# A change to a kernel

A Trainium2 kernel in Tile for eight cores. Each change is traced through the code before it is run; then its result is given, and at the end why.

## The inputs

From the reference program:

~~~python
kernel_name = 'mk_sandwich_d1_jaxref_r8_5be1b3'
~~~

The reference program's inputs, by name, type and shape, before any split over the cores:

~~~text
L0_attn_hidden_states: bfloat16 [2, 2048, 256]
L0_attn_ln_w: bfloat16 [256]
L0_attn_ln_b: bfloat16 [256]
L0_attn_W_in: bfloat16 [256, 1288]
L0_attn_dt_bias: bfloat16 [8]
L0_attn_A_log: bfloat16 [8]
L0_attn_D: bfloat16 [8]
L0_attn_norm_w: bfloat16 [512]
L0_attn_W_out: bfloat16 [512, 256]
L0_attn_fc1_w: bfloat16 [256, 1024]
L0_attn_fc1_b: bfloat16 [1024]
L0_attn_fc2_w: bfloat16 [1024, 256]
L0_attn_fc2_b: bfloat16 [256]
L0_ffn_gate_w: bfloat16 [8, 256]
L0_ffn_w1: bfloat16 [8, 176, 256]
L0_ffn_w2: bfloat16 [8, 176, 256]
L0_ffn_w3: bfloat16 [8, 256, 176]
L0_ffn_sw1: bfloat16 [352, 256]
L0_ffn_sw2: bfloat16 [352, 256]
L0_ffn_sw3: bfloat16 [256, 352]
~~~

## The kernel

This version passes the check below.

~~~python
import numpy as np
import ml_dtypes
import concourse.bass as bass
import concourse.tile as tile
from concourse import mybir
F32 = mybir.dt.float32
BF = mybir.dt.bfloat16
U32 = mybir.dt.uint32
ALU = mybir.AluOpType
ACT = mybir.ActivationFunctionType
AX = mybir.AxisListType
GROUPS = [list(range(8))]
EPS = 1e-5
A8 = ("core_a", "core_b", "hbm")
def input_shard_spec():
    return {
        "L0_attn_hidden_states": ("core_a", ("core_b", "hbm"), None),
        "L0_ffn_w1": (A8, None, None),
        "L0_ffn_w2": (A8, None, None),
        "L0_ffn_w3": (None, A8, None),
        "L0_ffn_sw1": (A8, None),
        "L0_ffn_sw2": (A8, None),
        "L0_ffn_sw3": (A8, None),
    }
def _consts():
    k = np.arange(128)
    ident = np.eye(128)
    ones = np.ones((128, 128))
    maskneg = np.where(k[:, None] > k[None, :], -30000.0, 0.0)
    sel_c = np.zeros((128, 8))
    sel_n = np.zeros((128, 8))
    for r in range(24):
        sel_c[r, r % 8] = 1.0
        sel_n[24 + r, r % 8] = 1.0
    sel_e = np.zeros((128, 4, 2, 64))
    for i in range(4):
        for gg in range(2):
            sel_e[:, i, gg, :] = sel_c[:, gg * 4 + i][:, None]
    cb = np.concatenate([ident, ones, sel_c, sel_n, sel_e.reshape(128, 512), maskneg], axis=1).astype(ml_dtypes.bfloat16)
    tri_u = (k[:, None] <= k[None, :]).astype(np.float32)
    tri_s = (k[:, None] > k[None, :]).astype(np.float32)
    cf = np.concatenate([tri_u, tri_s, np.ones((128, 128), np.float32)], axis=1).astype(np.float32)
    tab = np.zeros((8, 128, 6), np.float32)
    for me in range(8):
        for j in range(3):
            tab[me, :, j] = 1.0 if j < me % 4 else 0.0
            tab[me, :, 3 + j] = 0.0 if j < me % 4 else 1.0
    return cb, cf, tab
def kernel(tc, ins, outs):
    nc = tc.nc
    g = {k[3:].replace("attn_", "").replace("ffn_", ""): v for k, v in ins.items()}
    out = outs[0]
    cb_np, cf_np, tab_np = _consts()
    cb_d = nc.inline_tensor(cb_np, name="cb_d")
    cf_d = nc.inline_tensor(cf_np, name="cf_d")
    tab_d = nc.inline_tensor(tab_np, name="tab_d")
    ENG = mybir.EngineType
    def mm(o, l, r, start, stop):
        return nc.tensor.matmul(o, lhsT=l, rhs=r, start=start, stop=stop)
    def drain(*gens):
        gens = [(iter(x[0]), x[1]) if isinstance(x, tuple) else (iter(x), 1) for x in gens]
        while gens:
            for x in list(gens):
                for _ in range(x[1]):
                    if next(x[0], "end") == "end":
                        gens.remove(x)
                        break
    V, S, P = nc.vector, nc.scalar, nc.gpsimd
    with tc.sbuf_pool(name="w", bufs=1) as wp, tc.sbuf_pool(name="a", bufs=1) as ap, \
            tc.sbuf_pool(name="r", bufs=3) as rp, tc.psum_pool(name="ps", bufs=6) as pp, \
            tc.psum_pool(name="pacc", bufs=2) as pap, \
            tc.manual_schedule(engines={ENG.PE, ENG.Activation, ENG.DVE, ENG.Pool}):
        def ps(shape, dt=F32):
            return pp.tile(shape, dt, name="ps", tag="ps")
        def acc():
            return pap.tile([128, 2, 256], F32, name="acc", tag="acc")
        S.preload_act_table_set("natural_log_exp_and_others")
        x = ap.tile([128, 4, 256], BF, name="x")
        nc.sync.dma_start(out=x[:], in_=g["hidden_states"].rearrange("b (c p) d -> p (b c) d", p=128))
        cb = wp.tile([128, 912], BF, name="cb")
        nc.scalar.dma_start(out=cb[:], in_=cb_d[:, :])
        wv = g["W_in"].rearrange("(k p) n -> p k n", p=128)
        lnv = wp.tile([4, 128], BF, name="lnv")
        nc.sync.dma_start(out=lnv[0:2, :], in_=g["ln_w"].rearrange("(k p) -> k p", p=128))
        nc.sync.dma_start(out=lnv[2:4, :], in_=g["ln_b"].rearrange("(k p) -> k p", p=128))
        win = wp.tile([128, 2, 776], BF, name="win")
        nc.sync.dma_start(out=win[:], in_=wv[:, :, 512:1288])
        rowt = wp.tile([1, 280], BF, name="rowt")
        nc.sync.dma_start(out=rowt[0:1, 0:8], in_=g["dt_bias"][:].unsqueeze(0))
        nc.sync.dma_start(out=rowt[0:1, 8:16], in_=g["A_log"][:].unsqueeze(0))
        cf = wp.tile([128, 384], F32, name="cf")
        nc.sync.dma_start(out=cf[:], in_=cf_d[:, :])
        w3r = wp.tile([32, 8, 220], BF, name="w3r")
        nc.sync.dma_start(out=w3r[:, :, 0:176], in_=g["w3"].rearrange("e c i -> c e i"))
        nc.sync.dma_start(out=w3r[:, :, 176:220], in_=g["sw3"].rearrange("c (r j) -> c r j", r=8))
        wr = wp.tile([110, 2, 2, 256], BF, name="wr")
        for m, (wn, sn) in enumerate((("w1", "sw1"), ("w2", "sw2"))):
            nc.sync.dma_start(out=wr[:, m, 0, :], in_=g[wn][0, 0:110, :])
            nc.sync.dma_start(out=wr[0:66, m, 1, :], in_=g[wn][0, 110:176, :])
            nc.sync.dma_start(out=wr[66:110, m, 1, :], in_=g[sn][:, :])
        wzr = wp.tile([128, 2, 512], BF, name="wzr")
        nc.sync.dma_start(out=wzr[:], in_=wv[:, :, 0:512])
        nc.sync.dma_start(out=rowt[0:1, 16:24], in_=g["D"][:].unsqueeze(0))
        nc.sync.dma_start(out=rowt[0:1, 24:280], in_=g["fc2_b"][:].unsqueeze(0))
        vec = wp.tile([12, 128], BF, name="vec")
        nc.sync.dma_start(out=vec[0:8, :], in_=g["fc1_b"].rearrange("(k p) -> k p", p=128))
        nw = g["norm_w"].rearrange("(g i p) -> i g p", g=2, i=4)
        nc.sync.dma_start(out=vec[8:12, :].rearrange("i (g p) -> i g p", g=2), in_=nw)
        gwr = wp.tile([8, 256], BF, name="gwr")
        nc.sync.dma_start(out=gwr[:], in_=g["gate_w"][:, :])
        fc1 = wp.tile([128, 2, 1024], BF, name="fc1")
        nc.sync.dma_start(out=fc1[:], in_=g["fc1_w"].rearrange("(k p) n -> p k n", p=128))
        tab = wp.tile([128, 6], F32, name="tab")
        pid = nc.sync.partition_id()
        nc.sync.dma_start(out=tab[:], in_=tab_d[bass.ds(pid, 1), :, :].rearrange("o p f -> p (o f)"))
        fc2 = wp.tile([128, 8, 256], BF, name="fc2")
        nc.sync.dma_start(out=fc2[:], in_=g["fc2_w"].rearrange("(k p) n -> p k n", p=128))
        wo = wp.tile([128, 4, 256], BF, name="wo")
        for gg in range(2):
            nc.sync.dma_start(out=wo[64 * gg:64 * gg + 64, :, :],
                              in_=g["W_out"].rearrange("(g i p) n -> g p i n", g=2, i=4)[gg])
        ident = cb[:, 0:128]
        ones_bf = cb[:, 128:256]
        sel_c = cb[:, 256:264]
        sel_n = cb[:, 264:272]
        sel_e = cb[:, 272:784].rearrange("p (i q) -> p i q", i=4)
        maskneg = cb[:, 784:912]
        tri_u, tri_s, ones_f = cf[:, 0:128], cf[:, 128:256], cf[:, 256:384]
        wm = wp.tile([128, 512], BF, name="wm")
        V.memset(wm[:], 0.0)
        wps0 = ps([128, 512])
        for _ in range(9):
            mm(wps0[:], wm[:, 0:128], wm[:], True, True)
        epst = wp.tile([128, 2], F32, name="epst")
        P.memset(epst[:, 0:1], EPS)
        P.memset(epst[:, 1:2], EPS * EPS)
        mhalf = wp.tile([128, 2], F32, name="mhalf")
        P.memset(mhalf[:], -0.5)
        spl = ap.tile([128, 4, 128], BF, name="spl")
        P.memset(spl[:], 0.0)
        btz = ap.tile([128, 2, 512], BF, name="btz")
        V.memset(btz[:], 0.0)
        wsend = wp.tile([128, 16, 88], BF, name="wsend")
        P.memset(wsend[:, 12:16, :], 0.0)
        w3p = wp.tile([32, 14, 8, 16], BF, name="w3p")
        P.memset(w3p[:, 13], 0.0)
        iot = wp.tile([128, 8], F32, name="iot")
        P.iota(iot[:], pattern=[[1, 8]], base=0, channel_multiplier=0, allow_small_or_imprecise_dtypes=True)
        sbd = ap.tile([128, 4, 4, 128], BF, name="sbd")
        P.memset(sbd[:], 0.0)
        lcw = ap.tile([128, 3, 4], F32, name="lcw")
        P.memset(lcw[:], 1.0)
        def pw(dst):
            P.tensor_tensor(out=dst, in0=dst, in1=mhalf[:, 0:dst.shape[-1]], op=ALU.pow)
        vpid = V.partition_id()
        base = (vpid // 4) * 4
        st = ap.tile([128, 4, 6], F32, name="st0")
        mv = ap.tile([128, 4, 2], F32, name="mv0")
        rs = ap.tile([128, 4, 3], F32, name="rs0")
        xh = ap.tile([128, 4, 256], BF, name="xh")
        hsT = ap.tile([128, 2, 512], BF, name="hsT")
        vps = ps([128, 16], BF)
        nc.tensor.transpose(vps[:, 0:4], lnv[:], cb[0:4, 0:4])
        vecs = wp.tile([128, 16], F32, name="vecs")
        for a in range(2):
            cs = slice(2 * a, 2 * a + 2)
            for c in (2 * a, 2 * a + 1):
                V.bn_stats(out=st[:, c, :], in_=x[:, c, :])
            for c in (2 * a, 2 * a + 1):
                V.bn_aggr(out=mv[:, c, :], in_=st[:, c, :])
            S.activation(out=rs[:, cs, 1], in_=mv[:, cs, 1], func=ACT.Ln, scale=1.0 + EPS, bias=epst[:, 1:2])
            S.activation(out=rs[:, cs, 1], in_=rs[:, cs, 1], func=ACT.Exp, scale=-0.5)
        V.tensor_copy(out=vecs[:, 0:4], in_=vps[:, 0:4])
        tps = [ps([128, 512], BF) for _ in range(2)]
        for a in range(2):
            for c in (2 * a, 2 * a + 1):
                V.tensor_scalar(out=xh[:, c, :], in0=x[:, c, :], scalar1=mv[:, c, 0:1], scalar2=rs[:, c, 1:2],
                                op0=ALU.subtract, op1=ALU.mult)
        for a in range(2):
            for c in (2 * a, 2 * a + 1):
                for k in range(2):
                    nc.tensor.transpose(tps[a][:, k * 256 + (c % 2) * 128:k * 256 + (c % 2) * 128 + 128], xh[:, c, k * 128:(k + 1) * 128], ident)
            ta = slice(a * 256, a * 256 + 256)
            V.tensor_scalar(out=hsT[:, 0, ta], in0=tps[a][:, 0:256], scalar1=vecs[:, 0:1], scalar2=vecs[:, 2:3],
                            op0=ALU.mult, op1=ALU.add)
            V.tensor_scalar(out=hsT[:, 1, ta], in0=tps[a][:, 256:512], scalar1=vecs[:, 1:2], scalar2=vecs[:, 3:4],
                            op0=ALU.mult, op1=ALU.add)
        wc = wp.tile([128, 2, 4, 2, 64], BF, name="wc")
        wz = wp.tile([128, 2, 4, 2, 64], BF, name="wz")
        for k in range(2):
            P.tensor_copy(out=wc[:, k], in_=win[:, k, 256:768].rearrange("p (g i n) -> p i g n", g=2, i=4))
        P.tensor_copy(out=w3p[:, 0:13], in_=w3r[:, :, 0:208].rearrange("c e (b j) -> c b e j", j=16))
        P.tensor_copy(out=w3p[:, 13, :, 0:12], in_=w3r[:, :, 208:220])
        rps = ps([128, 40])
        mm(rps[:, 0:8], ones_bf[0:1, :], rowt[:, 8:16], True, True)
        negA = wp.tile([128, 8], F32, name="negA")
        S.activation(out=negA[:], in_=rps[:, 0:8], func=ACT.Exp)
        S.activation(out=rs[:, :, 0], in_=mv[:, :, 1], func=ACT.Ln, bias=epst[:, 0:1])
        S.activation(out=rs[:, :, 0], in_=rs[:, :, 0], func=ACT.Exp, scale=-0.5)
        s1 = ap.tile([128, 4, 256], F32, name="s1")
        def res0(c):
            P.tensor_scalar(out=s1[:, c, :], in0=x[:, c, :], scalar1=mv[:, c, 0:1], scalar2=rs[:, c, 0:1],
                            op0=ALU.subtract, op1=ALU.mult)
        res0(0)
        res0(1)
        dtps = ps([128, 4, 8])
        mm(dtps[:], ones_bf[0:1, :], rowt[:, 0:8].unsqueeze(1).to_broadcast([1, 4, 8]), True, False)
        for c in range(4):
            for k in range(2):
                mm(dtps[:, c, :], hsT[:, k, c * 128:(c + 1) * 128], win[:, k, 768:776], False, c == 3 and k == 1)
        dts = ap.tile([128, 8, 32], F32, name="dts")
        def d4(i):
            return dts[:, i, :].rearrange("p (c h) -> p c h", c=4)
        xt = ap.tile([128, 4, 256], BF, name="xt")
        dv, dn, du, dw, dl, dd, da, dln = range(8)
        def gen_dt():
            V.tensor_copy(out=d4(dv), in_=dtps[:])
            V.scalar_tensor_tensor(out=dts[:, dn, :], in0=dts[:, dv, :], scalar=-1.0, in1=dts[:, dv, :], op0=ALU.mult, op1=ALU.min)
            S.activation(out=dts[:, du, :], in_=dts[:, dn, :], func=ACT.Exp)
            yield
            S.activation(out=dts[:, dl, :], in_=dts[:, du, :], func=ACT.Ln, bias=1.0)
            V.tensor_scalar(out=dts[:, dw, :], in0=dts[:, du, :], scalar1=1.0, scalar2=-1.0, op0=ALU.add, op1=ALU.add)
            V.tensor_sub(out=dts[:, dw, :], in0=dts[:, du, :], in1=dts[:, dw, :])
            yield
            V.tensor_add(out=dts[:, dw, :], in0=dts[:, dw, :], in1=dts[:, dl, :])
            V.scalar_tensor_tensor(out=dts[:, dd, :], in0=dts[:, dv, :], scalar=0.0, in1=dts[:, dw, :], op0=ALU.max, op1=ALU.add)
            V.scalar_tensor_tensor(out=d4(da), in0=d4(dd), scalar=-1.0, in1=negA[:].unsqueeze(1).to_broadcast([128, 4, 8]), op0=ALU.mult, op1=ALU.mult)
            V.tensor_scalar(out=dts[:, dn, :], in0=dts[:, dd, :], scalar1=2.0 ** -60, scalar2=None, op0=ALU.max)
            V.tensor_scalar(out=dts[:, da, :], in0=dts[:, da, :], scalar1=-110.0, scalar2=None, op0=ALU.max)
            S.activation(out=dts[:, dln, :], in_=dts[:, dn, :], func=ACT.Ln)
            yield
            V.tensor_tensor(out=dts[:, dln, :], in0=dts[:, dln, :], in1=dts[:, dv, :], op=ALU.min)
        CT = ap.tile([128, 4, 512], BF, name="CT")
        def gen_proj():
            for c in range(4):
                tp = ps([128, 256])
                for k in range(2):
                    mm(tp[:], hsT[:, k, c * 128:(c + 1) * 128], win[:, k, 0:256], k == 0, k == 1)
                S.copy(out=xt[:, c, :], in_=tp[:])
                yield
        drain(gen_dt(), gen_proj())
        cps_ = {}
        def ctp(i):
            cps_[i] = ps([128, 512])
            for k in range(2):
                mm(cps_[i][:], wc[:, k, i].rearrange("p g n -> p (g n)"), hsT[:, k, :], k == 0, k == 1)
        def cte(i):
            S.copy(out=CT[:, i, :], in_=cps_[i][:])
        bp = ps([128, 512])
        for k in range(2):
            mm(bp[:], win[:, k, 128:256], hsT[:, k, :], k == 0, k == 1)
        for gg in range(2):
            S.copy(out=btz[64 * gg:64 * gg + 64, gg, :], in_=bp[64 * gg:64 * gg + 64, :])
        ctp(0)
        ctp(1)
        cps = ps([128, 3, 32])
        mm(cps[:, 0, :], tri_u, dts[:, da, :], True, True)
        mm(cps[:, 1, :], tri_s, dts[:, da, :], True, True)
        mm(cps[:, 2, :], ones_f, dts[:, da, :], True, True)
        ctp(2)
        ctp(3)
        wps = ps([128, 4, 220], BF)
        for m in range(2):
            for k in range(2):
                for hh in range(2):
                    nc.tensor.transpose(wps[:, m * 2 + k, hh * 110:hh * 110 + 110], wr[:, m, hh, k * 128:k * 128 + 128],
                                        cb[0:110, 0:110])
        cq = ap.tile([128, 2, 4, 8], F32, name="cq")
        cqf = cq[:].rearrange("p q c h -> p (q c h)")
        wst = ap.tile([128, 32], F32, name="wst")
        V.tensor_tensor(out=wst[:], in0=cps[:, 1, :], in1=dts[:, dln, :], op=ALU.add)
        S.activation(out=wst[:], in_=wst[:], func=ACT.Exp)
        V.tensor_copy(out=cq[:, 0, :, :], in_=cps[:, 0, :].rearrange("p (c h) -> p c h", c=4))
        V.tensor_tensor(out=cq[:, 1, :, :], in0=d4(dln), in1=cps[:, 0, :].rearrange("p (c h) -> p c h", c=4), op=ALU.subtract)
        totg = ap.tile([128, 4, 4], F32, name="totg")
        for gg in range(2):
            V.tensor_copy(out=totg[64 * gg:64 * gg + 64, :, :],
                          in_=cps[64 * gg:64 * gg + 64, 2, :].rearrange("p (c h) -> p c h", c=4)[:, :, gg * 4:gg * 4 + 4])
        edec = ap.tile([128, 4, 4], F32, name="edec")
        S.activation(out=edec[:], in_=totg[:], func=ACT.Exp)
        for i in range(4):
            cte(i)
        msg = ap.tile([128, 260], F32, name="msg")
        spv = spl[:, :, 0:48].rearrange("p c (q j h) -> p j q c h", q=2, j=3)
        rem = ap.tile([128, 2, 4, 8], F32, name="rem")
        V.tensor_copy(out=spv[:, 0], in_=cq[:])
        V.tensor_sub(out=rem[:], in0=cq[:], in1=spv[:, 0])
        V.tensor_sub(out=spv[:, 1], in0=cq[:], in1=spv[:, 0])
        V.tensor_sub(out=spv[:, 2], in0=rem[:], in1=spv[:, 1])
        stp = ps([128, 512], BF)
        for c in range(4):
            nc.tensor.transpose(stp[:, c * 128:(c + 1) * 128], spl[:, c, :], ident)
        T = ap.tile([128, 512], BF, name="T")
        V.tensor_copy(out=T[:], in_=stp[:])
        xw = ap.tile([128, 4, 8, 64], BF, name="xw")
        for c in range(4):
            (V if c == 1 else P).tensor_tensor(
                out=xw[:, c].rearrange("p (g i) q -> p g i q", g=2),
                in0=xt[:, c, 0:128].rearrange("p (g q) -> p g q", g=2).unsqueeze(2).to_broadcast([128, 2, 4, 64]),
                in1=wst[:, c * 8:c * 8 + 8].rearrange("p (g i) -> p g i", g=2).unsqueeze(3).to_broadcast([128, 2, 4, 64]),
                op=ALU.mult)
        epre = ap.tile([128, 4, 4], F32, name="epre")
        V.tensor_copy(out=epre[:, 0, :], in_=edec[:, 0, :])
        for c in range(1, 4):
            V.tensor_mul(out=epre[:, c, :] if c < 3 else msg[:, 256:260], in0=epre[:, c - 1, :], in1=edec[:, c, :])
        TS = ap.tile([128, 3, 4, 64], F32, name="TS")
        tmpS = ap.tile([128, 4, 64], F32, name="tmpS")
        def gen_st():
            for c in range(4):
                sp = ps([128, 4, 64])
                for gg in range(2):
                    mm(sp[64 * gg:64 * gg + 64], xt[:, c, 128 + gg * 64:192 + gg * 64], xw[:, c, gg * 4:gg * 4 + 4, :], True, True)
                dst = TS[:, c] if c < 3 else msg[:, 0:256].rearrange("p (i q) -> p i q", i=4)
                if c == 0:
                    V.tensor_copy(out=dst, in_=sp[:])
                else:
                    V.tensor_tensor(out=dst, in0=tmpS[:], in1=sp[:], op=ALU.add)
                if c < 3:
                    V.tensor_tensor(out=tmpS[:], in0=TS[:, c], in1=edec[:, c + 1, :].unsqueeze(2).to_broadcast([128, 4, 64]), op=ALU.mult)
                yield
        M = ap.tile([128, 4, 2, 512], BF, name="M")
        def gen_M(crange):
            for c in crange:
                tcs = slice(c * 128, c * 128 + 128)
                for gg in range(2):
                    dp = ps([128, 4, 128])
                    mm(dp[:], ident, maskneg.unsqueeze(1).to_broadcast([128, 4, 128]), True, False)
                    mm(dp[:], T[:, tcs], sel_n[:, gg * 4:gg * 4 + 4].unsqueeze(2).to_broadcast([128, 4, 128]), False, False)
                    for i in range(4):
                        mm(dp[:, i, :], sel_c[:, gg * 4 + i:gg * 4 + i + 1].to_broadcast([128, 128]), T[:, tcs], False, i == 3)
                    L = rp.tile([128, 4, 128], BF, name="L")
                    S.activation(out=L[:], in_=dp[:], func=ACT.Exp)
                    gp = ps([128, 4, 128])
                    mm(gp[:], btz[:, gg, tcs], CT[:, :, tcs], True, True)
                    V.tensor_tensor(out=M[:, c, gg, :].rearrange("p (i t) -> p i t", i=4), in0=gp[:], in1=L[:], op=ALU.mult)
                    yield
        CE = ap.tile([128, 4, 512], BF, name="CE")
        def gen_CE():
            for i in range(4):
                ep = ps([128, 512])
                mm(ep[:], sel_e[:, i, :], T[:], True, True)
                E_ = rp.tile([128, 512], BF, name="E_")
                S.activation(out=E_[:], in_=ep[:], func=ACT.Exp)
                V.tensor_tensor(out=CE[:, i, :], in0=CT[:, i, :], in1=E_[:], op=ALU.mult)
                yield
        W = wp.tile([128, 8, 1408], BF, name="W")
        gwT = wp.tile([128, 2, 8], BF, name="gwT")
        Dd = wp.tile([128, 8, 128], BF, name="Dd")
        rowb = wp.tile([128, 264], F32, name="rowb")
        def gen_W():
            wsu = wsend[:, :, 0:56].rearrange("p j (q b) -> p q j b", q=4)
            for q in range(4):
                S.copy(out=wsu[:, q, :, 0:13], in_=wps[:, q, 0:208].rearrange("p (b j) -> p j b", j=16))
                if q % 2:
                    yield
            S.copy(out=wsu[:, :, 0:12, 13], in_=wps[:, :, 208:220])
            w3ps = ps([128, 14, 32], BF)
            for b in range(14):
                nc.tensor.transpose(w3ps[:, b, :], w3p[:, b].rearrange("c e j -> c (e j)"), cb[0:32, 0:32])
            S.copy(out=wsend[:, 0:14, 56:88], in_=w3ps[:])
            yield
            gps = ps([128, 2, 8], BF)
            for k in range(2):
                nc.tensor.transpose(gps[:, k, :], gwr[:, k * 128:k * 128 + 128], cb[0:8, 0:8])
            S.copy(out=gwT[:], in_=gps[:])
            yield
        res0(2)
        res0(3)
        for k in range(2):
            P.tensor_copy(out=wz[:, k], in_=wzr[:, k].rearrange("p (g i n) -> p i g n", g=2, i=4))
        smsg = ap.tile([128, 8, 260], F32, name="smsg")
        prod = ap.tile([128, 3, 4, 64], F32, name="prod")
        Siv = ap.tile([128, 4, 64], F32, name="Si")
        def gen_si():
            eg = smsg[:, bass.ds(base, 3), 256:260]
            gf = ap.tile([128, 3, 4], F32, name="gf")
            u_, v_ = (tab[:, 3 * q:3 * q + 3].unsqueeze(2).to_broadcast([128, 3, 4]) for q in range(2))
            V.tensor_tensor(out=gf[:], in0=eg, in1=u_, op=ALU.mult)
            V.tensor_tensor(out=gf[:], in0=gf[:], in1=v_, op=ALU.add)
            V.tensor_tensor(out=lcw[:, 0], in0=gf[:, 1], in1=gf[:, 2], op=ALU.mult)
            V.tensor_copy(out=lcw[:, 1], in_=gf[:, 2])
            V.tensor_tensor(out=lcw[:], in0=lcw[:], in1=u_, op=ALU.mult)
            V.tensor_tensor(out=prod[:], in0=smsg[:, bass.ds(base, 3), 0:256].rearrange("p j (i q) -> p j i q", i=4),
                            in1=lcw[:].unsqueeze(3).to_broadcast([128, 3, 4, 64]), op=ALU.mult)
            V.tensor_add(out=prod[:, 0], in0=prod[:, 0], in1=prod[:, 1])
            V.tensor_add(out=Siv[:], in0=prod[:, 0], in1=prod[:, 2])
            yield
            for c in range(4):
                eng = V if c < 2 else P
                if c == 0:
                    for gg in range(2):
                        hs_ = slice(64 * gg, 64 * gg + 64)
                        V.tensor_copy(out=sbd[hs_, 0, :, gg * 64:gg * 64 + 64], in_=Siv[hs_])
                else:
                    t2 = rp.tile([128, 4, 64], F32, name="t2")
                    eng.tensor_tensor(out=t2[:], in0=Siv[:], in1=epre[:, c - 1, :].unsqueeze(2).to_broadcast([128, 4, 64]), op=ALU.mult)
                    for gg in range(2):
                        hs_ = slice(64 * gg, 64 * gg + 64)
                        eng.tensor_tensor(out=sbd[hs_, c, :, gg * 64:gg * 64 + 64], in0=t2[hs_], in1=TS[hs_, c - 1], op=ALU.add)
            yield
        gM, gC, gS, gW = gen_M((0, 1)), gen_CE(), gen_st(), gen_W()
        for u in range(4):
            next(gM)
            if u == 0:
                next(gS)
                next(gS)
            elif u < 3:
                next(gS)
            if u == 3:
                next(gC)
                next(gC)
            next(gW, None)
            if u == 1:
                rb = ps([128, 264])
                mm(rb[:], ones_bf[0:1, :], rowt[:, 16:280], True, True)
                V.tensor_copy(out=rowb[:], in_=rb[:])
                vps2 = ps([128, 12], BF)
                nc.tensor.transpose(vps2[:], vec[:], cb[0:12, 0:12])
                V.tensor_copy(out=vecs[:, 4:16], in_=vps2[:])
                for i in range(4):
                    V.tensor_scalar(out=wo[:, i, :], in0=wo[:, i, :], scalar1=vecs[:, 12 + i:13 + i], scalar2=None, op0=ALU.mult)
                P.tensor_tensor(out=Dd[:], in0=ident.unsqueeze(1).to_broadcast([128, 8, 128]),
                                in1=rowb[:, 0:8].unsqueeze(2).to_broadcast([128, 8, 128]), op=ALU.mult)
                P.tensor_tensor(out=s1[:], in0=s1[:], in1=rowb[:, 8:264].unsqueeze(1).to_broadcast([128, 4, 256]), op=ALU.add)
            if u == 2:
                with tc.collective(replica_groups=GROUPS, shared_outs=[smsg[:]], sems=1, stream="st") as cc:
                    (recv,) = cc.sems
                    cc.remote_dma_broadcast_einops(smsg[:], msg[:], remote_sem=recv, repeat="R p f -> S p R f")
                    cc.wait_inc(recv, 16, acquire=[smsg[:]])
        next(gC)
        next(gC)
        drain(gM, gC, gW)
        with tc.collective(replica_groups=GROUPS, shared_outs=[W[:]], sems=1, stream="w") as cc:
            (recv,) = cc.sems
            cc.remote_dma_broadcast_einops(W[:], wsend[:].rearrange("p j f -> p (j f)"), remote_sem=recv, repeat="R p f -> S p R f")
            cc.wait_inc(recv, 16, acquire=[W[:]])
        S.preload_act_table_set("gelu_apprx_tanh_and_others")
        gsi = gen_si()
        zs = ap.tile([128, 4, 512], BF, name="zs")
        def gen_z():
            for i in range(4):
                zp = ps([128, 512])
                for k in range(2):
                    mm(zp[:], wz[:, k, i].rearrange("p g n -> p (g n)"), hsT[:, k, :], k == 0, k == 1)
                th = rp.tile([128, 512], F32, name="th")
                S.activation(out=th[:], in_=zp[:], func=ACT.Tanh, scale=0.5)
                V.scalar_tensor_tensor(out=zs[:, i, :], in0=th[:], scalar=1.0, in1=zp[:], op0=ALU.add, op1=ALU.mult)
                yield
        hT = ap.tile([128, 8, 512], BF, name="hT")
        yg = ap.tile([128, 4, 512], BF, name="yg")
        sq = ap.tile([128, 4, 512], BF, name="sq")
        rq = ap.tile([128, 4], F32, name="rq")
        x1 = ap.tile([128, 4, 256], F32, name="x1")
        mr = ap.tile([128, 4], F32, name="mr")
        mr2 = ap.tile([128, 4], F32, name="mr2")
        xn1 = ap.tile([128, 4, 256], BF, name="xn1")
        xT = ap.tile([128, 2, 512], BF, name="xT")
        st_ = [ap.tile([128, 4, 6], F32, name=f"st{n}") for n in (1, 2, 3)]
        mv_ = [ap.tile([128, 4, 2], F32, name=f"mv{n}") for n in (1, 2, 3)]
        r_ = [ap.tile([128, 4], F32, name=f"r{n}") for n in (1, 2, 3)]
        cB = ap.tile([128, 512], BF, name="cB")
        def half(t):
            return slice(t * 256, t * 256 + 256), range(2 * t, 2 * t + 2), slice(2 * t, 2 * t + 2)
        def gen_fc1(t):
            ts, cr, cs = half(t)
            for j in range(8):
                hp = ps([128, 256])
                for k in range(2):
                    mm(hp[:], fc1[:, k, j * 128:j * 128 + 128], hsT[:, k, ts], k == 0, k == 1)
                S.activation(out=hT[:, j, ts], in_=hp[:], func=ACT.Gelu_apprx_tanh, bias=vecs[:, 4 + j:5 + j])
                yield
        def gen_fc2(t):
            ts, cr, cs = half(t)
            macc = acc()
            for j in range(8):
                for c in range(2):
                    mm(macc[:, c, :], hT[:, j, t * 256 + c * 128:t * 256 + c * 128 + 128], fc2[:, j, :], j == 0 and c == 0, j == 7 and c == 1)
                if j % 2:
                    yield
            V.tensor_tensor(out=s1[:, cs, :], in0=s1[:, cs, :], in1=macc[:], op=ALU.add)
        yps = {}
        def y_mm(t):
            ts, cr, cs = half(t)
            for c in cr:
                tcs = slice(c * 128, c * 128 + 128)
                yps[c] = ps([128, 4, 128])
                for i in range(4):
                    mm(yps[c][:, i, :], sbd[:, c, i, :], CE[:, i, tcs], i == 0, False)
            for c in cr:
                for lhs in range(2):
                    for gg in range(2):
                        r_m = Dd[:, gg * 4:gg * 4 + 4, :] if lhs == 0 else M[:, c, gg, :].rearrange("p (i t) -> p i t", i=4)
                        mm(yps[c][64 * gg:64 * gg + 64], xt[:, c, gg * 64:gg * 64 + 64], r_m, False, lhs == 1)
        def y_ev(t):
            for c in half(t)[1]:
                tcs = slice(c * 128, c * 128 + 128)
                V.scalar_tensor_tensor(out=yg[:, :, tcs], in0=yps[c][:], scalar=0.5, in1=zs[:, :, tcs], op0=ALU.mult, op1=ALU.mult)
                S.activation(out=sq[:, :, tcs], in_=yg[:, :, tcs], func=ACT.Square)
        def gen_yout(t, res):
            ts, cr, cs = half(t)
            aacc = acc()
            for n, c in enumerate(cr):
                tcs = slice(c * 128, c * 128 + 128)
                for i in range(4):
                    mm(aacc[:, n, :], yg[:, i, tcs], wo[:, i, :], n == 0 and i == 0, n == 1 and i == 3)
                yield
            qp = ps([128, 2])
            for n, c in enumerate(cr):
                tcs = slice(c * 128, c * 128 + 128)
                for i in range(4):
                    mm(qp[:, n:n + 1], sq[:, i, tcs], ones_bf[:, 0:1], n == 0 and i == 0, n == 1 and i == 3)
            V.tensor_scalar(out=rq[:, cs], in0=qp[:], scalar1=1.0 / 512, scalar2=EPS, op0=ALU.mult, op1=ALU.add)
            for c in cr:
                pw(rq[:, c:c + 1])
            res.append(aacc)
        def gen_ln(t, aacc):
            ts, cr, cs = half(t)
            def stats(q, c, src):
                V.bn_stats(out=st_[q][:, c, :], in_=src[:, c, :])
            def rst(q, c):
                V.bn_aggr(out=mv_[q][:, c, :], in_=st_[q][:, c, :])
                V.tensor_scalar(out=r_[q][:, c:c + 1], in0=mv_[q][:, c, 1:2], scalar1=EPS, scalar2=None, op0=ALU.add)
                pw(r_[q][:, c:c + 1])
            c0, c1 = cr
            for n, c in enumerate(cr):
                V.scalar_tensor_tensor(out=s1[:, c, :], in0=aacc[:, n, :], scalar=rq[:, c:c + 1], in1=s1[:, c, :], op0=ALU.mult, op1=ALU.add)
            yield
            stats(0, c0, s1)
            stats(0, c1, s1)
            rst(0, c0)
            rst(0, c1)
            yield
            for c in cr:
                V.scalar_tensor_tensor(out=x1[:, c, :], in0=s1[:, c, :], scalar=r_[0][:, c:c + 1], in1=x[:, c, :], op0=ALU.mult, op1=ALU.add)
            yield
            stats(1, c0, x1)
            stats(1, c1, x1)
            rst(1, c0)
            rst(1, c1)
            V.scalar_tensor_tensor(out=mr[:, cs], in0=mv_[0][:, cs, 0], scalar=-1.0, in1=r_[0][:, cs], op0=ALU.mult, op1=ALU.mult)
            yield
            V.scalar_tensor_tensor(out=mr2[:, c1:c1 + 1], in0=mv_[1][:, c1, 0:1], scalar=-1.0, in1=r_[1][:, c1:c1 + 1], op0=ALU.mult, op1=ALU.mult)
            V.tensor_scalar(out=xn1[:, c0, :], in0=x1[:, c0, :], scalar1=mv_[1][:, c0, 0:1], scalar2=r_[1][:, c0:c0 + 1], op0=ALU.subtract, op1=ALU.mult)
            S.activation(out=xn1[:, c1, :], in_=x1[:, c1, :], func=ACT.Identity, scale=r_[1][:, c1:c1 + 1], bias=mr2[:, c1:c1 + 1])
            yield
            tps = ps([128, 2, 256], BF)
            for n, c in enumerate(cr):
                for k in range(2):
                    nc.tensor.transpose(tps[:, k, n * 128:(n + 1) * 128], xn1[:, c, k * 128:(k + 1) * 128], ident)
            S.copy(out=xT[:, :, ts], in_=tps[:])
            yield
        def x1_fix(t):
            for c in half(t)[1]:
                S.activation(out=x1[:, c, :], in_=x1[:, c, :], func=ACT.Identity, bias=mr[:, c:c + 1])
        def gen_gate(t):
            ts, cr, cs = half(t)
            lps = ps([128, 2, 8])
            for n, c in enumerate(cr):
                for k in range(2):
                    mm(lps[:, n, :], xT[:, k, c * 128:c * 128 + 128], gwT[:, k, :], k == 0, k == 1)
            lgt = rp.tile([128, 2, 8], F32, name="lgt")
            V.tensor_copy(out=lgt[:], in_=lps[:])
            mx = rp.tile([128, 2, 8], F32, name="mx")
            ix = rp.tile([128, 2, 8], U32, name="ix")
            for c in range(2):
                V.max(out=mx[:, c, :], in_=lgt[:, c, :])
            pe = rp.tile([128, 2, 8], F32, name="pe")
            V.tensor_tensor(out=pe[:], in0=lgt[:], in1=mx[:, :, 0:1].to_broadcast([128, 2, 8]), op=ALU.subtract)
            S.activation(out=pe[:], in_=pe[:], func=ACT.Tanh, scale=0.5)
            yield
            for c in range(2):
                V.max_index(out=ix[:, c, :], in_max=mx[:, c, :], in_values=lgt[:, c, :])
            den = rp.tile([128, 2, 8], F32, name="den")
            ixf = rp.tile([128, 2, 2], F32, name="ixf")
            V.tensor_copy(out=ixf[:], in_=ix[:, :, 0:2])
            V.tensor_scalar(out=den[:], in0=pe[:], scalar1=-1.0, scalar2=1.0, op0=ALU.mult, op1=ALU.add)
            eq = rp.tile([128, 2, 2, 8], F32, name="eq")
            iob = iot[:].unsqueeze(1).to_broadcast([128, 2, 8])
            for q in range(2):
                V.tensor_tensor(out=eq[:, q], in0=iob, in1=ixf[:, :, q:q + 1].to_broadcast([128, 2, 8]), op=ALU.is_equal)
            V.reciprocal(out=den[:], in_=den[:])
            V.scalar_tensor_tensor(out=pe[:], in0=pe[:], scalar=1.0, in1=den[:], op0=ALU.add, op1=ALU.mult)
            V.tensor_tensor(out=eq[:, 0], in0=eq[:, 0], in1=eq[:, 1], op=ALU.add)
            sm = rp.tile([128, 2], F32, name="sm")
            V.tensor_reduce(out=sm[:], in_=pe[:], axis=AX.X, op=ALU.add)
            V.tensor_tensor(out=pe[:], in0=pe[:], in1=eq[:, 0], op=ALU.mult)
            comb = rp.tile([128, 2, 8, 16], BF, name="comb")
            V.reciprocal(out=sm[:], in_=sm[:])
            for c in range(2):
                V.tensor_scalar(out=comb[:, c], in0=pe[:, c].unsqueeze(2).to_broadcast([128, 8, 16]), scalar1=sm[:, c:c + 1], scalar2=None, op0=ALU.mult)
            yield
            cbp = ps([128, 256])
            for c in range(2):
                mm(cbp[:, c * 128:c * 128 + 128], comb[:, c].rearrange("p e j -> p (e j)"), ident, True, True)
            S.copy(out=cB[:, ts], in_=cbp[:])
            yield
        Wf = W[:].rearrange("p r (j f) -> p (r j) f", f=88)
        order = [11, 12, 13] + list(range(11))
        def gen_moe(t, res):
            ts, cr, cs = half(t)
            facc = None
            pend = []
            def down(bs, hh, first, last):
                for q, b in enumerate(bs):
                    for c in range(2):
                        mm(facc[:, c, :].rearrange("p (r j) -> p r j", r=8), hh[:, q, c * 128:c * 128 + 128],
                           W[:, :, b * 88 + 56:b * 88 + 88], first and q == 0 and c == 0, last and q == 1 and c == 1)
            slq = {}
            for n in range(9):
                if n < 7:
                    bs = order[2 * n:2 * n + 2]
                    h1 = ps([128, 2, 256])
                    h2 = ps([128, 2, 256])
                    for m, h in enumerate((h1, h2)):
                        for q, b in enumerate(bs):
                            for k in range(2):
                                mm(h[:, q, :], Wf[:, :, m * 28 + k * 14 + b], xT[:, k, ts], k == 0, k == 1)
                    sl = rp.tile([128, 2, 256], BF, name="sl")
                    S.activation(out=sl[:], in_=h1[:], func=ACT.Silu)
                    yield
                    if n == 1:
                        P.tensor_tensor(out=sl[:, 1], in0=sl[:, 1], in1=cB[:, ts], op=ALU.mult)
                    elif n > 1:
                        P.tensor_tensor(out=sl[:], in0=sl[:], in1=cB[:, ts].unsqueeze(1).to_broadcast([128, 2, 256]), op=ALU.mult)
                    slq[n] = (bs, sl, h2)
                if n >= 2:
                    if facc is None:
                        facc = acc()
                    down(slq[n - 2][0], slq[n - 2][1], n == 2, n == 8)
                if 1 <= n < 8:
                    bs_, sl_, h2_ = slq[n - 1]
                    hh = rp.tile([128, 2, 256], BF, name="hh")
                    V.tensor_tensor(out=hh[:], in0=h2_[:], in1=sl_[:], op=ALU.mult)
                    slq[n - 1] = (bs_, hh, None)
                if n == 8:
                    res.append(facc)
                yield
        resb = ap.tile([128, 4, 256], BF, name="resb")
        y2 = ap.tile([128, 4, 256], F32, name="y2")
        ov = out[:, :, :].flatten_outer_dims().rearrange("(r c p) d -> p r c d", r=8, c=4)
        def send(cs, nm):
            n_ = cs.stop - cs.start
            every = ap.tile([128, 8, n_, 256], BF, name=f"every{nm}")
            with tc.collective(replica_groups=GROUPS, shared_outs=[every[:]], sems=1, stream=f"o{nm}") as cc:
                (recv,) = cc.sems
                cc.remote_dma_broadcast_einops(every[:].rearrange("p r c d -> p r (c d)"), resb[:, cs, :].rearrange("p c d -> p (c d)"),
                                               remote_sem=recv, repeat="R p f -> S p R f")
                cc.wait_inc(recv, 16, acquire=[every[:]])
            for n in range(n_):
                nc.sync.dma_start(out=ov[:, :, cs.start + n], in_=every[:, :, n])
        def gen_out(t, facc):
            ts, cr, cs = half(t)
            for n, c in enumerate(cr):
                V.bn_stats(out=st_[2][:, c, :], in_=facc[:, n, :])
                V.bn_aggr(out=mv_[2][:, c, :], in_=st_[2][:, c, :])
                V.tensor_scalar(out=r_[2][:, c:c + 1], in0=mv_[2][:, c, 1:2], scalar1=EPS, scalar2=None, op0=ALU.add)
                pw(r_[2][:, c:c + 1])
            yield
            for n, c in enumerate(cr):
                V.tensor_scalar(out=y2[:, c, :], in0=facc[:, n, :], scalar1=mv_[2][:, c, 0:1], scalar2=r_[2][:, c:c + 1], op0=ALU.subtract, op1=ALU.mult)
                V.tensor_tensor(out=resb[:, c, :], in0=y2[:, c, :], in1=x1[:, c, :], op=ALU.add)
                if t == 1:
                    send(slice(c, c + 1), c)
                yield
            if t == 0:
                send(cs, "a")
            yield
        def seq(*fs):
            for f in fs:
                r = f()
                if r is not None:
                    yield from r
        ry, rf = [], []
        drain(gen_fc1(0))
        drain(gsi)
        drain(gen_z())
        S.preload_act_table_set("natural_log_exp_and_others")
        gM = gen_M((2, 3))
        next(gM)
        next(gM)
        y_mm(0)
        y_ev(0)
        drain(gen_fc2(0))
        drain(gen_yout(0, ry))
        lnA = gen_ln(0, ry[0])
        next(lnA)
        next(gM)
        next(lnA)
        next(gM)
        next(lnA)
        next(lnA)
        S.preload_act_table_set("gelu_apprx_tanh_and_others")
        drain(gen_fc1(1))
        S.preload_act_table_set("silu_and_others")
        drain(gen_fc2(1))
        y_mm(1)
        next(lnA)
        y_ev(1)
        yo = gen_yout(1, ry)
        gA, gB = gen_gate(0), gen_gate(1)
        next(lnA)
        next(yo)
        next(gA)
        next(yo)
        moe = gen_moe(0, rf)
        drain(yo)
        next(moe)
        next(moe)
        next(gA)
        lnB = gen_ln(1, ry[1])
        next(moe)
        next(gA)
        next(moe)
        next(lnB)
        next(lnB)
        next(moe)
        next(moe)
        next(lnB)
        next(lnB)
        next(moe)
        next(moe)
        next(lnB)
        next(moe)
        x1_fix(0)
        next(lnB)
        next(moe)
        next(moe)
        next(gB)
        next(moe)
        next(gB)
        next(moe)
        next(moe)
        moeB = gen_moe(1, rf)
        next(moeB)
        next(moe)
        next(moeB)
        next(moeB)
        next(gB)
        drain(moe)
        x1_fix(1)
        moe = moeB
        next(moe)
        next(moe)
        next(moe)
        drain(gen_out(0, rf[0]), moe)
        drain(gen_out(1, rf[1]))
~~~

## The check

Each version is built for the chip and then run in the instruction-level simulator with its race detector on. The run must end, and the outputs must be finite and agree with the reference within bounds. A version can fail by a data race, a semaphore race, a deadlock, NaN or inf, wrong values, a read of memory that it has not written, or a refusal by the build. The simulator fills memory that was never written with NaN and refuses most reads of bytes that still belong to an earlier tile. Tile gives a tile its slot at its first write; tiles of one tag take their slots in the order in which the code first writes them, while other ready work may be reordered; a deadlock over slots is found when the kernel is built. The race detector takes semaphore waits and drains, with what follows from them, as order. Queue order serves between TensorE's matmuls and transposes, except in the row-tile case below; on another engine it does not order a compute instruction's write after an earlier compute instruction's read, whatever the distance. It also counts as data races, when nothing orders them, two engines on one PSUM bank and 32-partition quadrant, reads included; two matmuls from different row tiles of one tiling mode into one bank and quadrant; and two Pool instructions in which different Q7 cores both read or both write the same 16 partitions, the cores being counted from each operand's start partition. A wait on an engine's compute instruction covers its earlier compute instructions. Most reads of SBUF or PSUM bytes last written under another tensor's name are refused, padding included.

## Change 1, to the kernel above

~~~diff
--- before.py
+++ after.py
@@ -596,43 +596,47 @@
             yield
         Wf = W[:].rearrange("p r (j f) -> p (r j) f", f=88)
         order = [11, 12, 13] + list(range(11))
-        def gen_moe(t, res):
-            ts, cr, cs = half(t)
+        def gen_moe(cr, res):
+            nt = 128 * len(cr)
+            ts = slice(cr[0] * 128, cr[0] * 128 + nt)
+            nb = 512 // nt
+            rounds = [order[i:i + nb] for i in range(0, 14, nb)] if nb == 2 else [order[0:3], order[3:7], order[7:11], order[11:14]]
+            R = len(rounds)
             facc = None
-            pend = []
+            slq = {}
             def down(bs, hh, first, last):
                 for q, b in enumerate(bs):
-                    for c in range(2):
+                    for c in range(len(cr)):
                         mm(facc[:, c, :].rearrange("p (r j) -> p r j", r=8), hh[:, q, c * 128:c * 128 + 128],
-                           W[:, :, b * 88 + 56:b * 88 + 88], first and q == 0 and c == 0, last and q == 1 and c == 1)
-            slq = {}
-            for n in range(9):
-                if n < 7:
-                    bs = order[2 * n:2 * n + 2]
-                    h1 = ps([128, 2, 256])
-                    h2 = ps([128, 2, 256])
+                           W[:, :, b * 88 + 56:b * 88 + 88], first and q == 0 and c == 0,
+                           last and q == len(bs) - 1 and c == len(cr) - 1)
+            for n in range(R + 2):
+                if n < R:
+                    bs = rounds[n]
+                    h1 = ps([128, len(bs), nt])
+                    h2 = ps([128, len(bs), nt])
                     for m, h in enumerate((h1, h2)):
                         for q, b in enumerate(bs):
                             for k in range(2):
                                 mm(h[:, q, :], Wf[:, :, m * 28 + k * 14 + b], xT[:, k, ts], k == 0, k == 1)
-                    sl = rp.tile([128, 2, 256], BF, name="sl")
-                    S.activation(out=sl[:], in_=h1[:], func=ACT.Silu)
+                    sl = rp.tile([128, nb, nt], BF, name="sl")
+                    S.activation(out=sl[:, 0:len(bs)], in_=h1[:], func=ACT.Silu)
                     yield
-                    if n == 1:
-                        P.tensor_tensor(out=sl[:, 1], in0=sl[:, 1], in1=cB[:, ts], op=ALU.mult)
-                    elif n > 1:
-                        P.tensor_tensor(out=sl[:], in0=sl[:], in1=cB[:, ts].unsqueeze(1).to_broadcast([128, 2, 256]), op=ALU.mult)
+                    q0 = sum(b >= 11 for b in bs)
+                    if q0 < len(bs):
+                        P.tensor_tensor(out=sl[:, q0:len(bs)], in0=sl[:, q0:len(bs)],
+                                        in1=cB[:, ts].unsqueeze(1).to_broadcast([128, len(bs) - q0, nt]), op=ALU.mult)
                     slq[n] = (bs, sl, h2)
                 if n >= 2:
                     if facc is None:
                         facc = acc()
-                    down(slq[n - 2][0], slq[n - 2][1], n == 2, n == 8)
-                if 1 <= n < 8:
+                    down(slq[n - 2][0], slq[n - 2][1], n == 2, n == R + 1)
+                if 1 <= n <= R:
                     bs_, sl_, h2_ = slq[n - 1]
-                    hh = rp.tile([128, 2, 256], BF, name="hh")
-                    V.tensor_tensor(out=hh[:], in0=h2_[:], in1=sl_[:], op=ALU.mult)
+                    hh = rp.tile([128, nb, nt], BF, name="hh")
+                    V.tensor_tensor(out=hh[:, 0:len(bs_)], in0=h2_[:], in1=sl_[:, 0:len(bs_)], op=ALU.mult)
                     slq[n - 1] = (bs_, hh, None)
-                if n == 8:
+                if n == R + 1:
                     res.append(facc)
                 yield
         resb = ap.tile([128, 4, 256], BF, name="resb")
@@ -648,8 +652,8 @@
                 cc.wait_inc(recv, 16, acquire=[every[:]])
             for n in range(n_):
                 nc.sync.dma_start(out=ov[:, :, cs.start + n], in_=every[:, :, n])
-        def gen_out(t, facc):
-            ts, cr, cs = half(t)
+        def gen_out(cr, facc):
+            cs = slice(cr[0], cr[0] + len(cr))
             for n, c in enumerate(cr):
                 V.bn_stats(out=st_[2][:, c, :], in_=facc[:, n, :])
                 V.bn_aggr(out=mv_[2][:, c, :], in_=st_[2][:, c, :])
@@ -659,11 +663,8 @@
             for n, c in enumerate(cr):
                 V.tensor_scalar(out=y2[:, c, :], in0=facc[:, n, :], scalar1=mv_[2][:, c, 0:1], scalar2=r_[2][:, c:c + 1], op0=ALU.subtract, op1=ALU.mult)
                 V.tensor_tensor(out=resb[:, c, :], in0=y2[:, c, :], in1=x1[:, c, :], op=ALU.add)
-                if t == 1:
-                    send(slice(c, c + 1), c)
                 yield
-            if t == 0:
-                send(cs, "a")
+            send(cs, cr[0])
             yield
         def seq(*fs):
             for f in fs:
@@ -702,7 +703,7 @@
         next(yo)
         next(gA)
         next(yo)
-        moe = gen_moe(0, rf)
+        moe = gen_moe((0, 1), rf)
         drain(yo)
         next(moe)
         next(moe)
@@ -730,7 +731,7 @@
         next(gB)
         next(moe)
         next(moe)
-        moeB = gen_moe(1, rf)
+        moeB = gen_moe((2,), rf)
         next(moeB)
         next(moe)
         next(moeB)
@@ -738,9 +739,28 @@
         next(gB)
         drain(moe)
         x1_fix(1)
-        moe = moeB
-        next(moe)
-        next(moe)
-        next(moe)
-        drain(gen_out(0, rf[0]), moe)
-        drain(gen_out(1, rf[1]))
+        o0 = gen_out((0, 1), rf[0])
+        next(moeB)
+        next(o0)
+        next(moeB)
+        next(o0)
+        next(moeB)
+        next(moeB)
+        next(o0)
+        next(o0)
+        next(moeB)
+        moeC = gen_moe((3,), rf)
+        next(moeC)
+        next(moeB)
+        next(moeC)
+        next(moeC)
+        drain(moeB)
+        o1 = gen_out((2,), rf[1])
+        next(moeC)
+        next(o1)
+        next(moeC)
+        next(moeC)
+        next(o1)
+        next(o1)
+        drain(moeC)
+        drain(gen_out((3,), rf[2]))
~~~

### Trace

1. The diff, hunk by hunk.
- `gen_moe(cr, res)`: takes a chunk tuple. `nt`, `ts`, `nb`, `rounds` and `R` replace fixed sizes. `h1`/`h2` (PSUM tag "ps", 6 slots), `sl` and `hh` (tags in `rp`, 3 slots) get new shapes; `facc` (tag "acc", 2 slots) keeps its shape.
- `down`: loops over `len(cr)` and `len(bs)`; the stop flag moves.
- Gate multiply: `q0` replaces the `n == 1` and `n > 1` cases.
- `gen_out(cr, facc)`: one `send(cs, cr[0])` at the end.
- Driver: A = `gen_moe((0, 1))`, B = `gen_moe((2,))`, C = `gen_moe((3,))`, interleaved with `o0`, `o1` and a last `gen_out((3,))`.

2. Round tables. For A, nt = 256 and nb = 2, so there are 7 rounds: [11,12], [13,0], [1,2], ... [9,10], R = 7. For B and C, nt = 128, nb = 4 and R = 4: `order[0:3]` = 11,12,13; `order[3:7]` = 0..3; `order[7:11]` = 4..7; `order[11:14]` = 8,9,10. All 14 blocks appear once.
Is the ungated set the same? Before, blocks 11, 12 and 13 skipped `cB`. Now `q0 = sum(b >= 11 for b in bs)`: A n=0 gives 2 (skip), n=1 gives 1 (multiply `sl[:, 1:2]`), later 0. B n=0 gives 3 = len (skip), later 0. The ungated blocks lead their round, so slicing from `q0` is exact.

3. Shapes and PSUM banks. `h1` is [128, 4, 128] F32 = 2048 bytes, one bank, or 1536 bytes for three blocks. Within it each `q` does k=0 with start, then k=1. Does the start of q=1 harm q=0? The Trainium skill's PSUM page states that such a start clears bits over the whole bank and not data. Block q=0 has already had its k=1 matmul, so its sum stays.
`facc` is a full bank, [128, 2, 256]. For B only `facc[:, 0, :]` is written, with start only at `first and q == 0 and c == 0`, and stop at q = 2, the last of the three blocks 8,9,10. `gen_out((2,))` reads `facc[:, n, :]` with n = 0 only, so the unwritten half is not touched.

4. Partial tiles. `sl` is [128, 4, 128] and rounds 0 and 3 write `sl[:, 0:3]`. Is block 3 ever read as NaN? The Pool multiply uses `q0:len(bs)`; the Vector multiply uses `0:len(bs_)` on `sl_` and `hh`, and all of `h2_[:]`, which has exactly len blocks. `down` enumerates `bs`, so q ≤ 2. No unwritten read. The `cB` broadcast [128, len - q0, nt] matches, and Pool's operands are all SBUF.

5. Step counts. A generator yields twice for n < R and once for the two remaining trips. A: 16 steps; B and C: 10 steps each. B#1 makes h(0); B#4 hh(0); B#6 takes `facc`, runs down(0) and hh(1); B#8 down(1), hh(2); B#9 down(2), hh(3); B#10 down(3) and append.
A has had 14 `next` calls before `moeB` is made; #15 follows B#1, and `drain(moe)` runs #16, which appends `rf[0]`. `o0 = gen_out((0, 1), rf[0])` follows that drain, so the index exists. B gets #1, #2, #3, then #4 to #8, then #9 after C#1, and `drain(moeB)` does #10; `rf[1]` is read after it. `rf[2]` is read after `drain(moeC)`.

6. Are operands ready? `xT` for half 1 comes from the sixth `next(lnB)`, before B#1. `cB[:, 256:512]` is written by the third `next(gB)`, after B#3; the first gated multiply of B comes in B#4 (n = 1 after its yield). C's first comes later still. `x1_fix(1)` precedes `o1`, and `x1_fix(0)` precedes `o0`, so `resb` adds the corrected residual.

7. Slots of "ps", in write order from A#13: h1A6, h2A6, h1B0, h2B0, h1B1, h2B1, cbp, h1B2, h2B2, h1B3, h2B3, h1C0, h2C0, h1C1, h2C1. Does any tile need one whose reader is issued later? h2A6 is read in A#15, before B#3. Tile k needs tile k-6 under strict rotation: h1B2 needs h2A6; h1B3 needs h2B0, read in B#4; h1C0 needs h2B1, read in B#6; h2C1 needs h2B2, read in B#8. All readers are earlier. At C#1 only h2B3 is live beside the new pair. B#9 frees it before C#3.

8. Slots of `sl` and `hh` (3 each). At B#3, slA6 was freed by A#15; slB0 and slB1 are live. At C#1, slB3 and slC0 are live. At most two at once. `hh`: hhB1 is written in B#6 after down(0) has read hhB0, hhB3 in B#9 after down(2); hhC0 arrives in C#4, after B is drained. Sizes in bytes equal the former 512 elements, so SBUF does not grow.

9. Slots of "acc", the place where a third `facc` could lock. Order: fc2(0), yout(0), fc2(1), yout(1), A, B, C on two slots. B's first write (B#6) needs yout(1), consumed by `lnB` long before. C's first write is C#6 and needs A's `facc`. Its last readers are `o0` steps 2 and 3 (`y2[:, c, :]`). `o0` gets four `next` calls before C even exists, so the reads are issued first. B's `facc`, read in o1#1 and o1#2, is in the other slot. This closes.

10. Sends. Each `gen_out` has len + 2 steps: `o0` gets 4, so `send(slice(0, 2), 0)` runs; `o1` gets 3, so chunk 2 is sent; the last is drained. Names every0, every2 and every3 differ, streams o0, o2 and o3 differ, and the sizes match everya, every2 and every3 of before. Each collective has its own semaphore and waits 16. Could a send stall later work into a cycle? Every core issues the three collectives in the same order, and each send reads only `resb` columns written earlier by `V.tensor_tensor`. `ov[:, :, cs.start + n]` covers chunks 0,1 / 2 / 3 once each. Later `resb` writes touch other chunks than the transfer in flight reads.

11. Weighing. The step counts, slot lifetimes and partial slices all close, and no bytes lose their writer. Tile adds the semaphores for the new tile shapes. The riskiest new access is C's `facc = acc()` on the slot of A's sum; the third `next(o0)`, ahead of `moeC = gen_moe((3,), rf)`, closes it. What remains is the inside of the collective helper, whose lines are not printed. The forecast is a pass.

Verdict before the run: it passes the check (chance of passing: 88 in 100).

### Result

The version passed the check.

## Why change 1 passed

A near version read memory that it had not written, or went out of bounds:

~~~text
concourse.bass_interp.WorkerFailure: Worker process crashed during simulation: 1 (exit code 1), 2 (exit code 1), 3 (exit code 1), 5 (exit code 1), 6 (exit code 1), 8 (exit code 1)
Worker 1 raised RuntimeError: Attempt to read data for sbuf tensor cB_522 (id: 91) accessed memory that's uninitialized
(The other workers' errors are in this exception's `raised`, and on stderr.)
~~~

From that version to this one:

~~~diff
--- before.py
+++ after.py
@@ -601,5 +601,5 @@
             ts = slice(cr[0] * 128, cr[0] * 128 + nt)
             nb = 512 // nt
-            rounds = [order[i:i + nb] for i in range(0, 14, nb)]
+            rounds = [order[i:i + nb] for i in range(0, 14, nb)] if nb == 2 else [order[0:3], order[3:7], order[7:11], order[11:14]]
             R = len(rounds)
             facc = None
~~~

The fragile place is B's first read of `cB`. Columns 256:512 are written by `S.copy(out=cB[:, ts], in_=cbp[:])` on the third `next(gB)`, and the driver makes that call after B's third step. A gate multiply in B's round 0 would run in step 2, before that write.

In this version `rounds` gives `order[0:3]`, blocks 11, 12 and 13. `q0 = sum(b >= 11 for b in bs)` is 3 = `len(bs)`, so `if q0 < len(bs)` skips the multiply. The first read of `cB` by B is then in step 4, round 1, after the write.

The near version cut `order` in plain fours. Round 0 was 11, 12, 13, 0, so q0 = 3 of 4, and `sl[:, 3:4]` was multiplied by `cB[:, 256:384]` in step 2. A dependency on a write that the code issues later cannot help such a read. The message names `cB_522` as uninitialized and names no instruction. The only reads of `cB` are the gate multiplies; A's rounds are the same in both versions and C's multiplies come after the write, so that multiply is the reader.

The rule, from the check and the message: bytes that a multiply such as this one reads must be written before their first read. The kernel before change 1 kept it because its rounds 0 and 1 held 11, 12 and 13, 0, with block 0 multiplied only in step 4.

On a chip. No chip run of this version is shown, and a pass in the simulator leaves that open.

The trace in hindsight. Steps 2 and 6 decided it: step 2 finds "B n=0 gives 3 = len (skip)", and step 6 puts the write "after B#3" and the first gated multiply in B#4. The recount of 16, 10 and 10 steps, the 14 earlier calls, the "ps" order and the "acc" rotation agrees with the code. 

Step 11 names C's `facc` slot as the riskiest access; the near run shows that the `cB` read was a place where a small regrouping fails. Step 11 leaves the inside of the collective helper open, since its lines are not printed; the pass settles that doubt for the simulator only.

To carry over. When the work of a hand-interleaved generator is regrouped into larger rounds, recount at which step each round first reads a buffer that another generator writes, and compare it with the driver call that writes it.
